# A change to a kernel

A Trainium2 kernel in Tile. Each change is traced through the code before it is run; then its result is given, and at the end why.

## The inputs

From the reference program:

~~~python
kernel_name = 'mk_gnn_resnorm_d4_gnn_r8_47b7a5'
~~~

The reference program's inputs, by name, type and shape:

~~~text
x: float32 [12500, 64]
src: int32 [412500]
dst: int32 [412500]
edge_attr_32: float32 [412500, 32]
edge_type_64: int32 [412500]
edge_weight1: float32 [412500, 1]
L0_gnn_basis: float32 [64, 64, 64]
L0_gnn_comp: float32 [64, 64]
L0_gnn_bias: float32 [64]
L0_gnn_res_w: float32 [64, 64]
L0_gnn_res_b: float32 [64]
L0_gnn_gamma: float32 [64]
L0_gnn_beta: float32 [64]
L1_gnn_W1: float32 [64, 128]
L1_gnn_b1: float32 [128]
L1_gnn_W2: float32 [128, 64]
L1_gnn_b2: float32 [64]
L2_gnn_mW1: float32 [160, 128]
L2_gnn_mb1: float32 [128]
L2_gnn_mW2: float32 [128, 64]
L2_gnn_mb2: float32 [64]
L2_gnn_uW1: float32 [128, 128]
L2_gnn_ub1: float32 [128]
L2_gnn_uW2: float32 [128, 64]
L2_gnn_ub2: float32 [64]
~~~

## The kernel

This version passes the check below. Parts that the changes do not touch are left out, as marked.

~~~python
from contextlib import ExitStack
import numpy as np
import concourse.bacc as bacc
import concourse.bass as bass
import concourse.tile as tile
from concourse import mybir
from concourse.bass_utils import run_bass_kernel_spmd
from concourse.masks import make_identity
F32 = mybir.dt.float32
F16 = mybir.dt.float16
BF16 = mybir.dt.bfloat16
I32 = mybir.dt.int32
F8 = mybir.dt.float8e4
AF = mybir.ActivationFunctionType
OP = mybir.AluOpType
# ... lines 16 to 20 left out
R = 64
# ... lines 22 to 24 left out
CA = 18
# ... lines 26 to 38 left out
class Dims:
    def __init__(self, N, E):
# ... lines 41 to 45 left out
        self.NA = -(-self.T // CA)
        self.NCH = -(-self.T // CT)
        self.TP = max(self.NA * CA, self.NCH * CT)
# ... lines 49 to 54 left out
        self.NG = self.ND * SB * self.GPB
        self.NQ = -(-(self.NG + 1) // 128)
        assert N % W == 0
    def tiles(self, c, size=CT):
# ... lines 59 to 87 left out
def pack(inp, spec):
    cols = []
    for _, w, rows in spec:
# ... lines 91 to 93 left out
        cols.append(c)
# ... lines 95 to 99 left out
def host_layout(inp, N, E):
# ... lines 101 to 107 left out
    tlast = np.append(dst[127::128], dst[-1:])[: d.T]
# ... lines 109 to 114 left out
    a = dict(
# ... lines 116 to 123 left out
        tspan=np.stack([pad(t, 128 * nq, 0).reshape(128, nq) for t in (tfirst, tlast)], axis=1),
        slot=np.repeat(pad(tfirst, d.NA * CA, BIG).reshape(d.NA, CA), SPAN, axis=1).T,
# ... lines 126 to 128 left out
        origins=np.array(
            [W * d.seg(c, CA) for c in range(d.NA)] + [W * d.seg(c, CT) for c in range(d.NCH)],
# ... lines 131 to 145 left out
class Gnn:
    def __init__(self, tc, N, E, ap, out, ctx):
        self.tc, self.nc, self.d, self.ap, self.out = tc, tc.nc, Dims(N, E), ap, out
        self.cp = ctx.enter_context(tc.tile_pool(name="cp", bufs=1))
        self.dr = ctx.enter_context(tc.tile_pool(name="dr", bufs=1, space=DRAM))
    def setup(self):
# ... lines 152 to 182 left out
        nc.vector.tensor_scalar(self.center, self.II, 1.0 / D, None, op0=OP.subtract)
# ... lines 184 to 199 left out
        self.off = const("off", [1, d.NA + d.NCH], I32)
# ... lines 201 to 225 left out
    def places(self, pool):
        nc, d, ap = self.nc, self.d, self.ap
        n = d.NA + d.NCH
# ... lines 229 to 237 left out
        nc.vector.tensor_tensor(off, t["bases"], t["origins"], op=OP.subtract)
# ... lines 239 to 242 left out
        nc.vector.tensor_tensor(f, t["basesx"], t["bases"], op=OP.subtract)
# ... lines 244 to 251 left out
        nc.vector.tensor_tensor(g, sp[:, 1, :], sp[:, 0, :], op=OP.subtract)
        nc.vector.tensor_scalar(g, g, float(SPAN - 1), None, op0=OP.is_gt)
        nc.vector.tensor_reduce(self.badcol[:, 21:22], g, axis=AX.X, op=OP.max)
    def prep(self, pp, pool):
# ... lines 256 to 272 left out
        at = pool.tile([128, NQ], I32, name="at")
        below(top[:, None, :].to_broadcast([128, NQ, RW]), cnt)
        nc.vector.tensor_scalar(at, cnt, 1.0, 0.0, op0=OP.subtract, op1=OP.max)
        yield
        for lev, table in ((0, ap["dmid"]), (1, ap["drows"])):
# ... lines 278 to 285 left out
            if lev == 0:
                t = pool.tile([128, NQ], F32, name="ridx")
                nc.vector.tensor_scalar(t, cnt, 1.0, 0.0, op0=OP.subtract, op1=OP.max)
# ... lines 289 to 291 left out
        nc.vector.scalar_tensor_tensor(rp, at, float(RW), cnt, op0=OP.mult, op1=OP.add)
# ... lines 293 to 305 left out
        nc.vector.tensor_tensor(gs, rpn, rpT, op=OP.subtract)
# ... lines 307 to 381 left out
    def keys(self, pool):
# ... lines 383 to 385 left out
        def load(i):
            sl = slice(i * q, min(d.T, i * q + q))
            t = []
            for k in ("src_n", "dst_n", "dstx_n"):
                t.append(pool.tile([128, q], I32, name="k" + k)[:, : sl.stop - sl.start])
                nc.scalar.dma_start(t[-1], ap[k][:, sl])
            return (sl, *t)
        def use(i, sl, s, t, u):
            n = sl.stop - sl.start
            hi = pool.tile([128, q], I32, name="khi", bufs=1)[:, :n]
            nc.vector.tensor_scalar(hi, s, 1.0 / BK, -0.498, op0=OP.mult, op1=OP.add)
            kl = pool.tile([128, q, 2], F32, name="kkl")[:, :n, :]
            nc.vector.scalar_tensor_tensor(
                kl[:, :, 0], t, float(d.NB), hi, op0=OP.mult, op1=OP.add
            )
            nc.vector.scalar_tensor_tensor(
                kl[:, :, 1], hi, float(-BK), s, op0=OP.mult, op1=OP.add
# ... lines 403 to 411 left out
        kp = pool.tile([128, pw, 2], F32, name="kp", bufs=1)
        nc.vector.memset(kp, float(1 << 22))
        full = npad // pw
        nc.scalar.dma_start(
            self.KL[e0 : e0 + full * pw, :].rearrange("(p t) v -> p t v", t=pw), kp[:full]
        )
        rest = npad - full * pw
        if rest:
            nc.scalar.dma_start(
                self.KL[e0 + full * pw :, :].rearrange("(p t) v -> p t v", t=rest), kp[:1, :rest]
# ... lines 422 to 434 left out
        for i, (k, p, n, j, of) in enumerate(pieces):
# ... lines 436 to 476 left out
                )
        return pv
    def rel_weights(self, Wr, pool, pp):
        nc = self.nc
        bas = [self.load_basis(q, pool, 8) for q in range(8)]
        yield
        for q in range(8):
            pv = self.products(bas[q], pp.tile([128, 512], F32, name="cps"), R // 2)
            nc.scalar.activation(
                Wr[:, :, 8 * q : 8 * q + 8].rearrange("i r o -> i o r"), pv, AF.Copy
            )
            yield
    def layer0(self, rest):
        nc, tc, d, ap = self.nc, self.tc, self.d, self.ap
        tp = tc.tile_pool
        with ExitStack() as c0:
            pool = lambda name, bufs, **k: c0.enter_context(tp(name=name, bufs=bufs, **k))
            self.one = pool("l0", 1)
            self.bp = pool("l0b", 2)
            self.gp = pool("l0g", 4)
            self.two = pool("l0t", 2)
            self.oh = pool("l0o", 8)
            self.segp = pool("l0s", 2)
            self.ps_s = pool("l0ps", 3, space=PSUM)
            self.pc = pool("l0pc", 3, space=PSUM)
            self.pm = pool("l0pm", 1, space=PSUM)
            self.layer0_chunks(rest)
    def layer0_chunks(self, rest):
        nc, tc, d, ap = self.nc, self.tc, self.d, self.ap
        NA, HR, NPAIR = d.NA, R // 2, CA // 2
        QT = QB * CA
        OHW = SPAN * HR
        tiles = lambda c: d.tiles(c, CA) if 0 <= c < NA else 0
        batch, G, X, S, OH = {}, {}, {}, {}, {}
        def load(b):
            sl = slice(b * QT, min(d.TP, b * QT + QT))
            n = sl.stop - sl.start
            t = {}
            for k, src, bufs in (("idx", "src_t", 2), ("et", "et_t", 1), ("dt", "dst_t", 1)):
                t[k] = self.bp.tile([128, QT], I32, name=k, bufs=bufs)[:, :n]
                nc.sync.dma_start(t[k], ap[src][:, sl])
            t["tb"] = self.bp.tile([128, QT], I32, name="tb", bufs=1)[:, :n]
            nc.sync.dma_start(t["tb"], ap["tfirst"][0:1, sl].to_broadcast([128, n]))
            t["w"] = self.bp.tile([128, QT], F32, name="wq")[:, :n]
            nc.sync.dma_start(t["w"], ap["w_t"][:, sl])
            batch[b] = t
        def work(b):
            t = batch[b]
            n = t["w"].shape[1]
            t["key"] = self.bp.tile([128, QT], F32, name="key")[:, :n]
            nc.vector.tensor_tensor(t["key"], t["dt"], t["tb"], op=OP.subtract)
            t["nodes"] = self.bp.tile([128, QT, SPAN], F16, name="nodes")[:, :n, :]
            nc.vector.tensor_tensor(
                t["nodes"], t["key"].unsqueeze(2).to_broadcast([128, n, SPAN]),
                self.iota16[:, None, :SPAN].to_broadcast([128, n, SPAN]), op=OP.is_equal,
            )
            nc.vector.scalar_tensor_tensor(
                t["key"], t["et"], float(SPAN), t["key"], op0=OP.mult, op1=OP.add
            )
            nc.vector.tensor_scalar(t["w"], t["w"], self.wscale[:, 0:1], None, op0=OP.mult)
        def col(c, k):
            o = c % QB * CA
            return batch[c // QB][k][:, o : o + tiles(c)]
        def gather(c):
            G[c] = self.gp.tile([128, CA, D], F32, name="G")
            ix = col(c, "idx")
            for j in range(tiles(c)):
                nc.gpsimd.indirect_dma_start(
                    out=G[c][:, j, :], out_offset=None, in_=ap["x"],
                    in_offset=bass.IndirectOffsetOnAxis(ap=ix[:, j : j + 1], axis=0),
                )
        def weigh(c, u):
            a, b = 6 * u, min(6 * u + 6, tiles(c))
            if a >= b:
                return
            if u == 0:
                X[c] = self.two.tile([128, CA, 2 * D], F16, name="X")
            g, hi, lo = G[c][:, a:b, :], X[c][:, a:b, 0:D], X[c][:, a:b, D : 2 * D]
            for j in range(a, b):
                nc.scalar.activation(
# ... lines 557 to 563 stand in the diff
            for j in pair(c, p):
                o = OH[c, j] = self.oh.tile([128, 2 * OHW], F16, name="OH")
                nc.vector.tensor_scalar(
                    o, self.iota16[:, : 2 * OHW], col(c, "key")[:, j : j + 1], None,
                    op0=OP.is_equal,
                )
        def sums(c, p):
            js = pair(c, p)
            if not js:
                return
            if p == 0:
                S[c] = self.two.tile([128, HR, CA * SPAN], F32, name="S")
            ps = self.ps_s.tile([128, 2, OHW], F32, name="ps")
            for i, j in enumerate(js):
                o = OH.pop((c, j))
                for part in range(2):
                    for h in range(2):
                        nc.tensor.matmul(
                            ps[D * h : D * h + D, i, :], X[c][:, j, D * part : D * part + D],
                            o[:, OHW * h : OHW * h + OHW], start=(part == 0), stop=(part == 1),
                        )
            n, a = len(js), 2 * SPAN * p
            nc.scalar.activation(
                S[c][:, :, a : a + n * SPAN].rearrange("i r (j k) -> i j r k", k=SPAN),
                ps[:, :n, :].rearrange("i j (r k) -> i j r k", k=SPAN), AF.Copy,
            )
        pp = self.pm.tile([128, D + 1 + 128], F32, name="pp")
        ph, pa, hs, sel = pp[:, 0 : D + 1], pp[: D + 1, D + 1 :], {}, {}
        def degrees(c):
            m = tiles(c) * SPAN
            if m:
                nc.tensor.matmul(
                    ph[:m, D:], col(c, "nodes").rearrange("p j k -> p (j k)"),
                    self.ones16, start=True, stop=True,
                )
        def multiply(c, i):
            m = tiles(c) * SPAN
            if not m:
                return
            for r in range(4 * i, 4 * i + 4):
                nc.tensor.matmul(
                    ph[:m, :D], S[c][:, r, :m], Wr[:, r, :], start=(r == 0), stop=(r == HR - 1)
                )
            if i == NPAIR - 2:
                del S[c]
                hs[c] = self.two.tile([CA * SPAN, D + 1], F32, name="hs")
                nc.scalar.activation(hs[c][:m], ph[:m, :], AF.Copy)
                sel[c] = self.two.tile([CA * SPAN, 128], F32, name="sel")
                nc.vector.tensor_scalar(
                    sel[c], self.iota[: CA * SPAN, :], slot[:, c : c + 1], None, op0=OP.is_equal
                )
        def place(c):
            m = tiles(c) * SPAN
            if m:
                nc.tensor.matmul(pa, hs.pop(c)[:m], sel.pop(c)[:m], start=True, stop=True)
        cur = [-1, None]
        def add(c):
            if not tiles(c):
                return
            while cur[0] < d.seg(c, CA):
                advance()
            off = nc.vector.value_load(
                self.off[0:1, c : c + 1], min_val=0, max_val=W + OVER - 128
            )
            a = cur[1][:, bass.ds(off, 128)]
            nc.vector.scalar_tensor_tensor(
                a, pa, self.unscale[: D + 1, :], a, op0=OP.mult, op1=OP.add
            )
        def advance():
            j, A = cur
            B = None
            if j + 1 < d.NS:
                B = self.segp.tile([D + 1, W + OVER], F32, name="A")
                if A is None:
                    nc.vector.memset(B, 0.0)
                else:
                    nc.vector.tensor_copy(B[:, 0:OVER], A[:, W:])
                    nc.vector.memset(B[:, OVER:], 0.0)
                xg[j + 1] = self.segment_load(j + 1, self.segp)
            if A is not None:
                nc.sync.dma_start(self.degd[0:1, W * j : W * j + W], A[D : D + 1, 0:W])
                todo.extend(
                    self.segment(j, A[:D, 0:W], xg.pop(j), self.segp, self.pm, A[D : D + 1, 0:W])
                )
            cur[0], cur[1] = j + 1, B
        xg, todo, late = {}, [], []
        count = None
        groups = list(range(d.NG))
        load(0)
        Wr = self.one.tile([128, HR, D], F32, name="Wr")
        slot = self.one.tile([CA * SPAN, NA], F32, name="slot")
        init, prep, counts = ExitStack(), ExitStack(), ExitStack()
        gather(0)
        ip = init.enter_context(tc.tile_pool(name="in", bufs=1))
        side = lambda name, bufs: prep.enter_context(
            tc.tile_pool(name=name, bufs=bufs, side="right")
        )
        prep_ = self.prep(self.pm, side("pr", 1))
        keys = self.keys(side("row", 2))
        weights = self.rel_weights(Wr, ip, self.pc)
        next(prep_)
        next(prep_)
        self.scales(ip, self.pm)
        work(0)
        gather(1)
        for u in range(2):
            weigh(0, u)
        while late:
            late.pop(0)[1]()
        onehots(0, 0)
        rest()
        def more():
            si = ip.tile([CA * SPAN, NA], I32, name="si")
            nc.scalar.dma_start(si, ap["slot"])
            bi = ip.tile([CA * SPAN, NA], I32, name="bi")
            nc.scalar.dma_start(bi, ap["bases"][0:1, :NA].to_broadcast([CA * SPAN, NA]))
            nc.vector.tensor_tensor(slot, si, bi, op=OP.subtract)
            nc.vector.tensor_scalar(slot, slot, self.kmod[: CA * SPAN, :], None, op0=OP.add)
            self.places(ip)
            init.close()
        for c in range(NA + 2):
            if (c + 4) % QB == 0 and (c + 4) * CA < d.T:
                load((c + 4) // QB)
            if (c + 3) % QB == 0 and (c + 3) * CA < d.T:
                work((c + 3) // QB)
            if tiles(c + 2):
                gather(c + 2)
            for i in range(NPAIR):
                if i < NPAIR - 1:
                    onehots(c, i + 1)
                else:
                    onehots(c + 1, 0)
                sums(c, i)
                if i:
                    multiply(c - 1, i - 1)
                else:
# ... lines 700 to 713 stand in the diff
                elif i in (4, 7):
                    weigh(c + 1, (i - 4) // 3)
                if todo and i % 3 == 2:
                    todo.pop(0)()
                if c == 0:
                    next(weights, None)
                if c == 0 and i == NPAIR - 1:
                    more()
                if i % 4 == 1 and prep_:
                    prep_ = None if next(prep_, 1) else prep_
                if keys and next(keys, 1):
                    keys = None
# ... lines 726 to 732 stand in the diff
            for f in todo:
                f()
            del todo[:]
        counts.close()
    def segment_load(self, j, pool):
        xg = pool.tile([D, W], F32, name="xg")
        self.nc.sync.dma_start(xg, self.ap["xT"][:, W * j : W * j + W])
        return xg
    def segment(self, j, A, xg, pool, pp, deg=None):
        nc, st = self.nc, {}
        def f0():
            st["h"] = pool.tile([D, W], F32, name="hr")
            nc.scalar.activation(st["h"], A, AF.Relu, bias=self.bias)
            st["ps"] = pp.tile([128, 512], F32, name="pt")
            nc.tensor.matmul(st["ps"][:D, :W], self.rw, xg, start=True, stop=True)
            for k in range(SB if deg is not None else 0):
                nc.tensor.matmul(
                    st["ps"][:BK, W + k : W + k + 1], deg[:, BK * k : BK * k + BK],
                    self.ones[D : D + 1, 0:1], start=True, stop=True,
                )
        def f1():
            st["r"] = pool.tile([D, W], F32, name="rr")
            nc.scalar.activation(st["r"], st["ps"][:D, :W], AF.Relu, bias=self.resb)
            if deg is not None:
                nc.scalar.activation(
                    self.deg[:, SB * j : SB * j + SB], st["ps"][:BK, W : W + SB], AF.Copy
                )
        def f2():
            h = st["h"]
            nc.vector.tensor_tensor(h, h, st["r"], op=OP.add)
            nc.vector.bn_stats(self.st[:, j, :], h)
            nc.sync.dma_start(self.yTd[:, W * j : W * j + W], h)
        return [f0, f1, f2]
    def norm(self, pool, y, out, n, tag=""):
        nc = self.nc
        s = pool.tile([BK, n], F32, name="lns" + tag)
        nc.vector.tensor_reduce(s, y, axis=AX.X, op=OP.add)
        nc.vector.tensor_scalar(s, s, 1.0 / D, None, op0=OP.mult)
        nc.vector.tensor_tensor(y, y, s.unsqueeze(2).to_broadcast([BK, n, D]), op=OP.subtract)
        q = pool.tile([BK, n, D], F32, name="lnq" + tag)
        nc.scalar.activation(q, y, AF.Square)
        v = pool.tile([BK, n], F32, name="lnv" + tag)
        nc.vector.tensor_reduce(v, q, axis=AX.X, op=OP.add)
        nc.vector.tensor_scalar(v, v, 1.0 / D, EPS, op0=OP.mult, op1=OP.add)
        nc.scalar.activation(v, v, AF.Sqrt)
        nc.vector.reciprocal(v, v)
        nc.vector.tensor_tensor(out, y, v.unsqueeze(2).to_broadcast([BK, n, D]), op=OP.mult)
    def split2(self, y, dst):
        nc = self.nc
        nc.scalar.activation(dst[:, :, 0:D], y, AF.Copy)
        nc.vector.tensor_tensor(dst[:, :, D : 2 * D], y, dst[:, :, 0:D], op=OP.subtract)
    def finish0(self, pool, wp, pp, pst, table=None, after=iter(())):
        nc, d, ap = self.nc, self.d, self.ap
        x1 = self.x1
        up, lo = slice(D, 128), slice(0, D)
        mv = pool.tile([D, 2], F32, name="mv0")
        nc.vector.bn_aggr(mv, self.st)
        rs = pool.tile([D, 2], F32, name="rs0")
        r, sh = rs[:, 0:1], rs[:, 1:2]
        nc.vector.tensor_scalar(r, mv[:, 1:2], EPS, None, op0=OP.add)
        nc.scalar.activation(r, r, AF.Sqrt)
        nc.vector.reciprocal(r, r)
        nc.vector.tensor_tensor(r, r, self.gamma[:D], op=OP.mult)
        nc.vector.tensor_tensor(sh, mv[:, 0:1], r, op=OP.mult)
        nc.vector.tensor_tensor(sh, self.beta[:D], sh, op=OP.subtract)
        ps = pst.tile([128, 512], F32, name="pt")[:, :2]
        nc.tensor.matmul(ps, self.I2, rs, start=True, stop=True)
        rs = pool.tile([128, 2], F32, name="rs1")
        nc.vector.tensor_copy(rs, ps)
        dg = pool.tile([128, D], F32, name="dg2")
        nc.vector.tensor_copy(dg[up], self.center[up])
        nc.vector.tensor_scalar(dg[lo], self.center[lo], rs[lo, 0:1], None, op0=OP.mult)
        if table is None:
            self.make_dinv(pool, pst)
        dx = pool.tile([BK, d.NB], F32, name="dx")
        nc.vector.tensor_scalar(dx, self.dinv, XS if table is None else 1.0, None, op0=OP.mult)
        for p0 in range(0, d.NS, 2):
            p1 = min(d.NS, p0 + 2)
            n, sl, m = SB * (p1 - p0), slice(SB * p0, SB * p1), slice(W * p0, W * p1)
            yx = wp.tile([128, 2 * W], F32, name="yx")[:, : W * (p1 - p0)]
            nc.sync.dma_start(yx[lo], self.yTd[:, m])
# ... lines 814 to 844 left out
    def spread(self, src2, src2d, first, epilogue, todo, seen=None):
        nc, d = self.nc, self.d
        NB, HB = d.NB, d.NB // 4
        held = []
        def run():
            todo.pop(0)[1]()
        tail = self.uncounted(src2, src2d, epilogue, todo, held)
        ntail = d.T - d.CD * CA
        pace = min(1 / 4.6, ntail / max(1, d.ND * NB - first - 20))
        done = 0
        for s in range(d.ND):
            ps = self.pm.tile([128, 512], F32, name="mps")
            for quarter in range(4):
# ... lines 858 to 869 left out
                for h in range(HB):
                    hi = quarter * HB + h
                    if hi % (14 if s else 7) == 6 and todo:
                        run()
                    while s == 0 and any(j == hi // SB for j, _ in todo):
                        run()
                    nc.tensor.matmul(
                        ps[:, :W].rearrange("p (s d) -> p s d", d=BK), src2[:, hi, :],
                        C[:, :, h, :], start=(hi == 0), stop=(hi == NB - 1),
                    )
                    while done < (NB * s + hi - first) * pace:
# ... lines 881 to 893 left out
    def uncounted(self, src2, src2d, epilogue, todo, held):
        nc, d = self.nc, self.d
        cur = [d.ND - 2, None]
        G = {}
        def gather(c):
            n = d.tiles(c, CA) if c < d.NA else 0
# ... lines 900 to 907 left out
        def advance():
# ... lines 909 to 920 left out
            if A is not None:
                if j == d.ND - 1:
                    held.append(A[:, 0:W])
                else:
                    todo.append((j, lambda: own(j, A)))
# ... lines 926 to 936 left out
        for c in range(d.CD, d.NA):
# ... lines 938 to 960 left out
    def edges1(self, pool):
        nc, d, ap = self.nc, self.d, self.ap
        nc_ = d.NA - d.CD
        sl = slice(d.CD * CA, d.NA * CA)
# ... lines 965 to 969 left out
        nc.sync.dma_start(b, ap["bases"][0:1, d.CD : d.NA].to_broadcast([128, nc_]))
        v = self.tdl.rearrange("p (c j) -> p c j", j=CA)
        nc.vector.tensor_tensor(
            v, v.bitcast(I32), b.unsqueeze(2).to_broadcast([128, nc_, CA]), op=OP.subtract
# ... lines 974 to 1088 left out
    def layer2(self):
        nc, tc, d = self.nc, self.tc, self.d
        with ExitStack() as c1:
            pool = lambda name, bufs, **k: c1.enter_context(tc.tile_pool(name=name, bufs=bufs, **k))
# ... lines 1093 to 1099 left out
    def layer2_chunks(self):
# ... lines 1101 to 1103 left out
        def advance():
# ... lines 1105 to 1114 left out
            if A is not None:
                todo.extend(self.segment2(j, A[:, 0:W], ready.pop(j), self.segp, self.p2))
            cur[0], cur[1] = j + 1, B
        for c in range(d.NCH):
# ... lines 1119 to 1123 left out
            for u0 in range(0, n, UT):
# ... lines 1125 to 1127 left out
                G = self.gp.tile([128, UT, H], F32, name="G2")
# ... lines 1129 to 1134 left out
                at = self.two.tile([DE, UT * 128], F32, name="at")
# ... lines 1136 to 1162 left out
                def scatter(G=G, S=S, m=m, u0=u0, n=n, pacc=pacc, c=c):
# ... lines 1164 to 1168 left out
                    if u0 + m == n:
                        while cur[0] < d.seg(c, CT):
                            advance()
                        off = nc.vector.value_load(
                            self.off[0:1, d.NA + c : d.NA + c + 1],
# ... lines 1174 to 1177 left out
                pend.append(scatter)
                if len(pend) > 1:
                    pend.pop(0)()
                if todo:
                    todo.pop(0)()
# ... lines 1183 to 1207 left out
    def segment2(self, j, A, ready, pool, pp):
# ... lines 1209 to 1227 left out
        def f1():
# ... lines 1229 to 1231 left out
            nc.vector.tensor_tensor(y, y, wide(m), op=OP.subtract)
# ... lines 1233 to 1256 left out
    def slow_sum(self, width, messages, gp, sp, pq):
# ... lines 1258 to 1265 left out
        with tc.For_i(0, d.NCH, 1) as c:
# ... lines 1267 to 1269 left out
            nc.vector.tensor_tensor(
                di, dc.unsqueeze(2).to_broadcast([128, CT, 128]),
                self.iota[:, None, :128].to_broadcast([128, CT, 128]), op=OP.subtract,
# ... lines 1273 to 1291 left out
    def general(self):
        nc, tc, d, ap = self.nc, self.tc, self.d, self.ap
        NB, tp = d.NB, tc.tile_pool
# ... lines 1295 to 1301 left out
        def messages0(c, dc, gp):
            s, e, w = chunk("src_t", c, gp), chunk("et_t", c, gp), chunk("w_t", c, gp, F32)
            nc.vector.scalar_tensor_tensor(s, s, float(R), e, op0=OP.mult, op1=OP.add)
            G = gp.tile([128, CT, D + 1], F32, name="sG")
# ... lines 1306 to 1311 left out
        def messages1(table):
            def f(c, dc, gp):
                s = chunk("src_t", c, gp)
                G = gp.tile([128, CT, D], F32, name="sG")
# ... lines 1316 to 1318 left out
        def messages2(c, dc, gp):
# ... lines 1320 to 1326 left out
            G = gp.tile([128, CT, H], F32, name="sG2")
# ... lines 1328 to 1339 left out
        def summed(width, messages):
            with ExitStack() as c1:
                gp = c1.enter_context(tp(name="sg", bufs=1))
                sp = c1.enter_context(tp(name="ss", bufs=2))
                pq = c1.enter_context(tp(name="sq", bufs=2, space=PSUM))
                self.pre_ps = c1.enter_context(tp(name="sq2", bufs=2, space=PSUM))
                self.slow_sum(width, messages, gp, sp, pq)
        with ExitStack() as c1:
            zp = c1.enter_context(tp(name="sz", bufs=2))
            one = c1.enter_context(tp(name="sz1", bufs=1))
            pp = c1.enter_context(tp(name="szp", bufs=3, space=PSUM))
            self.rel_table(zt, one, zp, pp)
        nk = -(-d.N // 128)
        with ExitStack() as c0:
            aggp = c0.enter_context(tp(name="saggp", bufs=1))
# ... lines 1355 to 1358 left out
            with ExitStack() as c1:
                pool = c1.enter_context(tp(name="sd", bufs=1))
                zp = c1.enter_context(tp(name="sdz", bufs=2))
                pp = c1.enter_context(tp(name="sdp", bufs=2, space=PSUM))
# ... lines 1363 to 1367 left out
            with ExitStack() as c1:
                pool = c1.enter_context(tp(name="sf0", bufs=1))
                wp = c1.enter_context(tp(name="sf0w", bufs=1))
                pp = c1.enter_context(tp(name="sf0p", bufs=4, space=PSUM))
                pst = c1.enter_context(tp(name="sf0s", bufs=1, space=PSUM))
                self.finish0(pool, wp, pp, pst, table=Xd)
            for table, stages in ((Xd, 1), (Md, 2)):
                summed(D, messages1(table))
                with ExitStack() as c1:
                    ep = c1.enter_context(tp(name="sep", bufs=2))
                    pe = c1.enter_context(tp(name="spe", bufs=2, space=PSUM))
# ... lines 1379 to 1413 left out
            with ExitStack() as c1:
                pool = c1.enter_context(tp(name="sf2", bufs=2))
                pp = c1.enter_context(tp(name="sf2b", bufs=2, space=PSUM))
# ... lines 1417 to 1420 left out
    def rel_table(self, zt, one, zp, pp):
# ... lines 1422 to 1424 left out
        lo, up = slice(0, D), slice(D, 2 * D)
        for q in range(8):
# ... lines 1427 to 1432 left out
            nc.scalar.activation(to(M1, lo), pv[lo], AF.Copy)
            nc.scalar.activation(to(M3, up), pv[up], AF.Copy)
            r = zp.tile([2 * D, 8, R], F32, name="wr")
            nc.vector.tensor_tensor(r, pv, w1, op=OP.subtract)
# ... lines 1437 to 1439 left out
            nc.vector.tensor_tensor(to(M3, lo), r[lo], w2[lo], op=OP.subtract)
        M1, M3 = (t.rearrange("i r o -> i (r o)") for t in (M1, M3))
        ztn = zt.rearrange("(n r) o -> n (r o)", r=R)
        with self.tc.For_i(0, d.NB, 1) as b:
            xg = zp.tile([2 * D, BK], F32, name="xgz")
            for p in (lo, up):
# ... lines 1446 to 1449 left out
            nc.vector.tensor_copy(x3[lo], x1[lo])
            nc.vector.tensor_tensor(xg, xg, x1, op=OP.subtract)
            x2 = zp.tile([2 * D, BK], BF16, name="zx2")
            nc.scalar.activation(x2, xg, AF.Copy)
            nc.vector.tensor_tensor(x3[up], xg[up], x2[up], op=OP.subtract)
# ... lines 1455 to 1457 left out
                for i, (xs, ws) in enumerate(((x1, M1), (x2, M1), (x3, M3))):
                    for u in range(2):
                        c = 1024 * q + 512 * u
                        nc.tensor.matmul(
                            ps[:BK, 512 * u : 512 * u + 512], xs, ws[:, c : c + 512],
                            start=(i == 0), stop=(i == 2),
                        )
                nc.vector.tensor_copy(zb[:BK, 1024 * q : 1024 * q + 1024], ps[:BK, :])
            nc.sync.dma_start(ztn[bass.ds(b * BK, BK), :], zb[:BK, :])
    def run(self):
        nc, tc, d, ap = self.nc, self.tc, self.d, self.ap
        NB, tp = d.NB, tc.tile_pool
        rest = self.setup()
        with tc.manual_schedule():
            self.layer0(rest)
        with ExitStack() as c2:
            l1 = ExitStack()
            pool = lambda name, bufs, **k: l1.enter_context(tp(name=name, bufs=bufs, **k))
            l1p = pool("l1", 1)
            self.x1 = l1p.tile([BK, NB, D], F32, name="x1")
            self.M2 = l1p.tile([BK, NB, 2 * D], F16, name="M2")
            seen = l1p.tile([BK, SB * NB * BK // 80], I32, name="seen")
            nc.vector.memset(seen, 0)
            self.cin, self.tg, self.ta, self.ts = (
                pool("cin", 3), pool("l1g", 3), pool("l1a", 2), pool("l1o", 24)
            )
            self.pm, self.pt = pool("pm", 2, space=PSUM), pool("pt1", 1, space=PSUM)
            self.edges1(l1p)
            todo = []
            with tp(name="l1x", bufs=1, side="right") as l1x:
                self.X2 = l1x.tile([BK, NB, 2 * D], F16, name="X2")
                one = self.spread(
                    self.X2, self.X2d, NB, lambda s, ps, A: self.first_conv(s, ps, A, ep, pe),
                    todo, seen,
                )
                with ExitStack() as c1:
                    p0 = c1.enter_context(tp(name="f0", bufs=1))
                    wp = c1.enter_context(tp(name="f0w", bufs=3))
                    pp = c1.enter_context(tp(name="f0p", bufs=4, space=PSUM))
                    pst = c1.enter_context(tp(name="f0s", bufs=1, space=PSUM))
                    self.finish0(p0, wp, pp, pst, after=one)
                ep, pe = pool("ep", 2), pool("pe1", 4, space=PSUM)
                for _ in one:
                    pass
            l2p = c2.enter_context(tp(name="l2", bufs=1, side="right"))
            for i, _ in enumerate(self.spread(
                self.M2, self.M2d, NB, lambda s, ps, A: self.second_conv(s, ps, A, ep, pe), todo,
                seen,
            )):
                if i == NB:
                    self.edges2(l2p, ep)
            while todo:
                todo.pop(0)[1]()
            self.flag(pe, l1p, seen)
            l1.close()
            self.layer2()
        bad = nc.values_load(self.bad[0:1, 0:1], min_val=0, max_val=1)
        with tc.If(bad > 0):
            self.general()
    def edges2(self, pool, ep):
        nc, d, ap = self.nc, self.d, self.ap
        zq = ep.tile([128, H], F32, name="zq")
        nc.vector.memset(zq, 0.0)
        nc.scalar.dma_start(self.Qd[d.N :, :], zq)
        self.srci = pool.tile([128, d.TP], I32, name="srci")
        self.dl = pool.tile([128, d.TP], F32, name="dl")
        self.bp2 = pool.tile([128, d.NCH], F32, name="bp2")
        self.base2 = pool.tile([1, d.NCH], I32, name="base2")
        nc.sync.dma_start(self.srci, ap["src_t"])
        nc.sync.dma_start(self.base2, ap["bases"][0:1, d.NA :])
        b = ep.tile([128, d.NCH], I32, name="b2c")
        nc.sync.dma_start(b, ap["bases"][0:1, d.NA :].to_broadcast([128, d.NCH]))
        nc.vector.tensor_scalar(self.bp2, b, self.iotap[:, 0:1], None, op0=OP.add)
        nc.sync.dma_start(self.dl.bitcast(I32), ap["dst_t"])
        n = d.NCH * CT
        v = self.dl[:, :n].rearrange("p (c j) -> p c j", j=CT)
        nc.vector.tensor_tensor(
            v, v.bitcast(I32), b.unsqueeze(2).to_broadcast([128, d.NCH, CT]), op=OP.subtract
        )
class Counts:
# ... lines 1538 to 1544 stand in the diff
        self.pointers(0)
    def pointers(self, i):
        a = i * self.per
        if a < self.g.d.NG:
            self.ptr[i] = self.kp.tile([1, self.per], I32, name="rp5", bufs=3)
            self.g.nc.sync.dma_start(self.ptr[i], self.g.rp5d[0:1, a : a + self.per])
    def diagonal(self):
        C, b = self.done
        v = C[:BK, b, :]
        self.g.nc.vector.tensor_tensor(
            v, v, self.g.ident8[:BK, :BK], op=OP.add, saturate=False
        )
        self.writes = [(C.rearrange("p h d -> p (h d)"), b, i) for i in range(10)]
    def write(self):
        Cf, b, i = self.writes.pop(0)
        a, e = i * self.n8, min(self.g.d.NB * BK, (i + 1) * self.n8)
        self.g.nc.sync.dma_start(self.g.Cd[b // SB][:, b % SB, a:e], Cf[:BK, a:e])
    def group(self, g):
        nc, d = self.g.nc, self.g.d
        i, r = divmod(g, self.per)
        if r == 0:
            self.pointers(i + 1)
        off = nc.sync.value_load(self.ptr[i][0:1, r : r + 1], min_val=0, max_val=d.KLR - 256)
        t = self.kp.tile([128, 2, 2], F32, name="kt", bufs=24)
        nc.sync.dma_start(t, self.g.KL[bass.ds(off, 256), :].rearrange("(p j) v -> p j v", j=2))
        n, m = GQ * d.NB, []
        for j in range(2):
            hm = self.kp.tile([128, n], BF16, name="hm")
            nc.vector.tensor_scalar(
                hm, self.g.iota16[:, :n], t[:, j, 0:1], float(-n * g),
                op0=OP.subtract, op1=OP.is_equal,
            )
            lm = self.kp.tile([128, 128], BF16, name="lm")
            nc.vector.tensor_scalar(
                lm, self.g.iota16[:, :128], t[:, j, 1:2], None, op0=OP.is_equal
            )
            m.append((lm, hm))
        self.finish()
        self.waiting = (g, m)
    def finish(self):
        if self.waiting is None:
            return
        nc, d = self.g.nc, self.g.d
# ... lines 1588 to 1596 stand in the diff
        ps = self.g.pc.tile([128, 512], F32, name="cps")[:, : GQ * d.NB]
        for j, (lm, hm) in enumerate(m):
            nc.tensor.matmul(ps, lm, hm, start=(j == 0), stop=(j == 1))
        nc.scalar.activation(
            self.C[:, :, GQ * k : GQ * k + GQ].rearrange("p h d -> p d h"),
            ps.rearrange("p (d h) -> p d h", h=d.NB), AF.Copy, scale=CS, saturate=False,
        )
        if k == d.GPB - 1:
            self.done = (self.C, b)
    def end(self):
        self.finish()
        self.diagonal()
        while self.writes:
            self.write()
def gnn(tc, N, E, ap, out):
    with ExitStack() as ctx:
        Gnn(tc, N, E, ap, out, ctx).run()
def kernel(**inputs):
    inp = {k: np.asarray(v) for k, v in inputs.items()}
    N, E = inp["x"].shape[0], inp["src"].shape[0]
    arrays = host_layout(inp, N, E)
    nc = bacc.Bacc("TRN2", target_bir_lowering=False, num_devices=1)
    aps = {
        k: nc.dram_tensor("in_" + k, a.shape, mybir.dt.from_np(a.dtype), kind="ExternalInput").ap()
        for k, a in arrays.items()
    }
    out = nc.dram_tensor("out", (BK, N // BK * D), F32, kind="ExternalOutput").ap()
    with tile.TileContext(nc) as tc:
        gnn(tc, N, E, aps, out)
    r = run_bass_kernel_spmd(nc, [{"in_" + k: a for k, a in arrays.items()}], core_ids=[0])
    o = r.results[0]["out"]
    return np.ascontiguousarray(o.reshape(BK, N // BK, D).transpose(1, 0, 2)).reshape(N, D)
~~~

## The check

Each version is built for the chip and then run in the instruction-level simulator with its race detector on. The run must end, and the outputs must be finite and agree with the reference within bounds. A version can fail by a data race, a semaphore race, a deadlock, NaN or inf, wrong values, a read of memory that it has not written, or a refusal by the build. The simulator fills memory that was never written with NaN and refuses most reads of bytes that still belong to an earlier tile. Tile gives a tile its slot at its first write; tiles of one tag take their slots in the order in which the code first writes them, while other ready work may be reordered; a deadlock over slots is found when the kernel is built.

## Change 1, to the kernel above

~~~diff
--- before.py
+++ after.py
@@ -557,7 +557,7 @@
                     G[c][:, j, :], G[c][:, j, :], AF.Copy, scale=col(c, "w")[:, j : j + 1]
                 )
             nc.scalar.activation(hi, g, AF.Copy)
-            late.append([2, lambda: nc.vector.tensor_tensor(lo, g, hi, op=OP.subtract)])
+            late.append([4, lambda: nc.vector.tensor_tensor(lo, g, hi, op=OP.subtract)])
         def pair(c, p):
             return list(range(2 * p, min(2 * p + 2, tiles(c))))
         def onehots(c, p):
@@ -700,14 +700,14 @@
                     place(c - 2)
                     degrees(c - 1)
                 if count:
-                    left = max(0, (NA - 8 - c) * NPAIR - i)
+                    left = max(0, (NA - 6 - c) * NPAIR - i)
                     while len(groups) > count.pace * left:
                         count.group(groups.pop(0))
-                if late:
-                    late[0][0] -= 1
-                    if late[0][0] < 0:
-                        late.pop(0)[1]()
-                if i == 3:
+                for t in late:
+                    t[0] -= 1
+                if late and late[0][0] == 0:
+                    late.pop(0)[1]()
+                if i == 7:
                     add(c - 2)
                 if i == 1:
                     weigh(c, 2)
@@ -726,7 +726,7 @@
                 if c and not (prep_ or keys or count):
                     prep.close()
                     count = Counts(self, counts)
-                    count.pace = d.NG / ((NA - 8 - c) * NPAIR - i)
+                    count.pace = d.NG / ((NA - 6 - c) * NPAIR - i)
         count.end()
         while cur[0] < d.NS:
             advance()
@@ -1538,7 +1538,7 @@
     def __init__(self, g, stack):
         self.g = g
         self.cpool = stack.enter_context(g.tc.tile_pool(name="l0c", bufs=2))
-        self.kp = stack.enter_context(g.tc.tile_pool(name="l0k", bufs=10))
+        self.kp = stack.enter_context(g.tc.tile_pool(name="l0k", bufs=14))
         self.waiting, self.writes, self.ptr = None, [], {}
         self.per = 4 * g.d.GPB
         self.n8 = -(-g.d.NB * BK // 10)
@@ -1588,9 +1588,9 @@
         g, m = self.waiting
         self.waiting = None
         b, k = divmod(g, d.GPB)
-        if b and k == 2:
+        if b and k == 6:
             self.diagonal()
-        if k > 2 and k % 2 and self.writes:
+        if k > 6 and self.writes:
             self.write()
         if k == 0:
             self.C = self.cpool.tile([128, d.NB, BK], F8, name="C")
~~~

### Trace

1. The diff, hunk by hunk.
   - Hunk 1: in `weigh`, the delay stored in `late` goes from 2 to 4. The deferred instruction writes the low half of `X[c]` (tag "X", pool `two`, bufs=2) from `G[c]` (tag "G", bufs=4).
   - Hunk 2: in the chunk loop, `left` uses `NA - 6` instead of `NA - 8`; every entry in `late` is decremented each trip and popped at exactly 0, where before only the head was decremented and popped below 0; `add(c - 2)` moves from i == 3 to i == 7, which reads `pa` in the PSUM tile "pp" and updates the segment tile "A".
   - Hunk 3: `count.pace` uses `NA - 6`.
   - Hunk 4: pool `l0k` goes from bufs 10 to 14 (tags "hm" and "lm"; "rp5" and "kt" keep explicit bufs).
   - Hunk 5: `diagonal` at k == 6 instead of 2; `write` on every k > 6 instead of odd k > 2.

2. Loop constants. `CA = 18`, so `NPAIR = 9` and i runs 0..8. `weigh` covers tiles 6u to 6u+5: `weigh(c, 2)` at i == 1 gives tiles 12..17, `weigh(c + 1, 0)` at i == 4 gives 0..5, `weigh(c + 1, 1)` at i == 7 gives 6..11. The `if i == 1 / elif i in (4, 7)` lines stand after the pop in a trip.

3. When is the deferred low half issued? Old counting: an entry appended at i reads 2, 1, 0, -1 and pops on the third later trip. New counting: 4 is decremented on each of the next four trips and pops at i+4. Entry (c,2), appended at i=1, pops at i=5. Entry (c+1,0), appended at i=4, pops at i=8. Entry (c+1,1), appended at i=7, has trips 8, 0, 1, 2 and pops at i=2 of the next chunk. Pops fall at 2, 5, 8, so no two entries reach zero on one trip and the equality test does not skip an entry in the steady state.

4. Is each low half written before `sums` reads it? `sums(c, p)` reads `X[c][:, j, D:2D]` for j = 2p, 2p+1, and it stands before the pop in each trip. Tiles 0..5 pop at i=8 of chunk c-1, before `sums(c, 0)`. Tiles 6..11 are first read by `sums(c, 3)` and pop at i=2, after `sums(c, 2)` and before `sums(c, 3)`. Tiles 12..17 are first read by `sums(c, 6)` and pop at i=5, one trip earlier. Each write precedes its first read by one trip in code order, and the tile dependency then supplies the wait.

5. The first chunk. `weigh(0, 0)` and `weigh(0, 1)` run before the loop and `while late: late.pop(0)[1]()` drains both. At c=0, i=1 `weigh(0, 2)` appends 4 and pops at i=5, before `sums(0, 6)`. The list is empty before it, so the head is that entry. This closes.

6. The short last chunks. `weigh` returns at `if a >= b` without appending when tiles are absent, so entries only drop out; spacing stays at least three trips. The head is always the oldest and all start at 4, so the head reaches zero first. After the last real chunk NA-1 the loop still has c = NA and NA+1, and even an entry appended as late as c=NA-1, i=1, would pop at i=5.

7. Does the closure hold the right buffers? `lo`, `g` and `hi` are locals of each `weigh` call, so the lambda keeps its own views. For G: entry (c,2) reads `G[c]` at i=5 of chunk c. `gather(c + 2)` is issued at the head of chunk c and `gather(c + 4)`, the one that reuses that slot of four, at the head of chunk c+2. For X: `X[c+1]` is first written at i=4 of chunk c, while the slot's earlier owner `X[c-1]` finished with `sums(c-1, 8)`. At i=5 of chunk c the late write goes to `X[c]`, the other slot. Both close.

8. `add(c - 2)` at i == 7. `place(c - 2)` at i == 0 writes `pa`, columns 65..192 of "pp"; the tile is 193 fp32 = 772 bytes, one bank. In the same bank `degrees(c - 1)` writes column 64 and `multiply(c - 1, i - 1)` runs for i = 1..8, writing `ph[:m, :D]`. Could these matmuls destroy `pa` before `add` reads it? The PSUM page of the Trainium skill states that `first_mm` clears the written bits over the bank but not the data, and the unwritten bytes remain readable. `pa` was written by one matmul with start and stop both true and nothing adds to it afterwards, so its values survive.

9. Does the moved `add` split the accumulation group in `ph`? `multiply` with i = 0 starts at r == 0 at trip 1 and the group ends with r == HR-1 = 31 at i = 7, that is trip 8. At trip 7 `multiply(c - 1, 6)` precedes `add`, and trip 8 follows it. The VectorE read of `pa` falls mid-group, as it did at trip 3. That page says a synchronised read in the middle of a group is allowed, and Vector reads leave the bits alone. The same-bank pair on two engines is ordered by Tile's bank-level dependency. `degrees` puts its start=True before the group's start at trip 0, and column 64 keeps its data.

10. Is `add(c - 2)` before the next `place`? `place(c - 1)` runs at i == 0 of chunk c+1, after trip 7. `hs[c-1]` is copied by `multiply` with i == NPAIR-2 = 7, at trip 8, after `add`. The last add is c = NA+1, chunk NA-1, inside `range(NA + 2)`.

11. Does a later `advance()` upset "pp" or the tail? `advance` extends `todo`, popped at i%3 == 2, so the first pop after it is now i=8 instead of i=5. Segment stages f0, f1, f2 then run at 8, 2, 5. f0 reads A, whose tag in `segp` has 2 bufs; a second `advance` soon after would allocate the next "A" slot. Take `add` calling `advance` in chunk c at i=7, then again in chunk c+1 at i=7: f0 ran at i=8, f1 at i=2, f2 at i=5, all before. If the `while` advances twice within one `add`, B for j+2 needs the slot of A j, whose f0 is still unissued in `todo`. That hazard depended equally on `d.seg` at trip 3, with the backlog of three items drained in one chunk there as well; its lines are left out. The move leaves the spacing between successive `add` calls at nine trips. After the loop the code drains `while cur[0] < d.NS: advance()` with `todo` handled by the printed `for f in todo: f()` inside that loop.

12. Counting pace. `count.pace * left` with both offsets changed alike starts at d.NG and falls to 0 at c = NA-6, i=0, where every group is issued. The range ends at NA+1, so all groups run before `count.end()`. The divisor `(NA - 6 - c) * NPAIR - i` is larger than before, so it cannot become zero where the older one was positive.

13. Does the later `diagonal` still finish a block's writes? `self.done` is set by `finish` at k == GPB-1; `diagonal` for it runs at k=6 of the next block and queues ten writes, i in 0..9. `write` is tested in the same call, but 6 > 6 is false, so writes go at k = 7..16, one per group. Ten writes need GPB of at least 17. Before, odd k from 3 through 21 needed GPB of at least 22, unless a block ended with writes left over. The new last write comes earlier, so any GPB that drained before drains now.

14. Could C's two slots deadlock or be reused too soon? Tile C for block b+1 is taken at k == 0; C of block b-1 occupied that slot and its last write was at k=16 of block b. `self.done` is overwritten only at k = GPB-1, after k=6. The order holds. `end` runs `finish`, `diagonal` and the remaining writes.

15. Space for `l0k`. "hm" holds `GQ * d.NB` BF16 and "lm" 128 BF16 = 256 bytes; four more of each add 1,024 bytes plus 8*GQ*NB bytes. `finish` uses `[:, : GQ * d.NB]` of a 512-wide PSUM tile, so GQ*NB is at most 512 and the growth is at most 4*(1,024+256) = 5,120 bytes per partition. The total cannot be formed, as most pools' sizes depend on unseen lines; `prep.close()` frees the right-side pools before `Counts` is built. The growth is small.

16. Weighing. The riskiest new access is the read of the low half by `sums(c, 3)` and `sums(c, 6)`, one trip after its write; the pops at i = 2 and i = 5, fixed by `t[0] -= 1` over all entries, close it. The moved `add` is closed by `place` standing at i == 0 of the next chunk. What remains open is the `l0k` growth against an unseen total. The forecast is that the version passes.

Verdict before the run: it passes the check (chance of passing: 86 in 100).

### Result

The version passed the check.

## Why change 1 passed

A near version deadlocked:

~~~text
DeadlockException: Deadlock detected!
Tile G_4137 (needed by I-4140, InstDMACopy from kernel.py::544) is waiting for a slot of tag 'G' (without tag= or offset=, a tile's tag is its name) of pool 'l0g' (bufs=4); all of that tag's slots are held by G_1890, G_2453, G_3017, G_3578.
Tile X_3892 (needed by I-3899, InstActivation from kernel.py::559) is waiting for a slot of tag 'X' (without tag= or offset=, a tile's tag is its name) of pool 'l0t' (bufs=2); all of that tag's slots are held by X_2767, X_3338.
[cut]
~~~

From that version to this one:

~~~diff
--- before.py
+++ after.py
@@ -558,5 +558,5 @@
                 )
             nc.scalar.activation(hi, g, AF.Copy)
-            late.append([3, lambda: nc.vector.tensor_tensor(lo, g, hi, op=OP.subtract)])
+            late.append([4, lambda: nc.vector.tensor_tensor(lo, g, hi, op=OP.subtract)])
         def pair(c, p):
             return list(range(2 * p, min(2 * p + 2, tiles(c))))
@@ -704,8 +704,8 @@
                     while len(groups) > count.pace * left:
                         count.group(groups.pop(0))
-                if late:
-                    late[0][0] -= 1
-                    if late[0][0] < 0:
-                        late.pop(0)[1]()
+                for t in late:
+                    t[0] -= 1
+                if late and late[0][0] == 0:
+                    late.pop(0)[1]()
                 if i == 7:
                     add(c - 2)
~~~

The delicate place is the deferred low-half write, `nc.vector.tensor_tensor(lo, g, hi, op=OP.subtract)`. It must come before `sums` reads those columns of X, and before new G and X tiles need its slots. The loop `for t in late: t[0] -= 1` ages every entry. So one appended at i=1, 4 or 7 pops four trips later, at i=5, 8 or 2, one trip before `sums(c, 6)`, `sums(c, 0)` or `sums(c, 3)`.

The near version starts entries at 3 and decrements only `late[0][0]`, popping below 0. Each head therefore takes four trips, while a new entry arrives every three, so the backlog grows. Counting trips from c=0, entry (c,2) pops at trip 12c+5. X[c+2] is first written at trip 9c+13. From c=3 on (41 against 40) the write that would let X[c] go stands after the tile that needs its slot, and the gap grows by three trips a chunk; `tc.manual_schedule()` keeps each engine's written order, so at some such c the gap likely closes a cycle. The message fits. X_3892 waits on X_2767 and X_3338, likely X[7] on X[5] and X[6], where c=5 gives 65 against 58; G_4137 is likely G[9], requested at trip 63 while G[5] is among the four held.

The slot limits come from the `bufs` printed in the message, and the slot rule from the check's text. The build stopped the near version, so nothing of it reached a chip.

The trace in hindsight. Steps 3, 4 and 7 decided it: they give the pops at i = 2, 5 and 8, and place them before the reads by `sums` and before reuse of the G and X slots.

Step 12 is loose in "starts at d.NG": Counts is built at the end of a trip of the inner loop, with the divisor (NA-6-c)*9-i. `left` is first computed on the next trip, where it is one less, so the first product is just below d.NG. Its conclusion stands.

Step 11 rested on the left-out `d.seg` lines and step 15 on an unformed space total. The pass settles both for this build and its inputs; it settles nothing about the chip.

To carry over. When a deferred-work queue's delay or countdown changes, compare the trips each entry takes to drain with the trips between appends, then place each pop against its first reader and the reuse of the slots it holds.
